# A change to a kernel

A Trainium2 kernel in raw Bass. Each change is traced through the code before it is run; then its result is given, and at the end why.

## The inputs

The reference program's inputs, by name, type and shape:

~~~text
L0_attn_x: float32 [8, 256, 128]
L0_attn_Wz: float32 [128, 128]
L0_attn_bz: float32 [128]
L0_attn_Wza: float32 [128, 128]
L0_attn_bza: float32 [128]
L0_attn_Wy: float32 [128, 128]
L0_attn_by: float32 [128]
L0_attn_Wya: float32 [128, 128]
L0_attn_bya: float32 [128]
L0_attn_norm_w: float32 [128]
L0_attn_lc_re: float32 [128]
L0_attn_lc_im: float32 [128]
L0_ffn_router_w: float32 [8, 128]
L0_ffn_rg: float32 [8, 128, 512]
L0_ffn_ru: float32 [8, 128, 512]
L0_ffn_rd: float32 [8, 512, 128]
L0_ffn_sg: float32 [128, 1024]
L0_ffn_su: float32 [128, 1024]
L0_ffn_sd: float32 [1024, 128]
L1_attn_W_attn: float32 [128, 384]
L1_attn_b_attn: float32 [384]
L1_attn_W_proj: float32 [128, 128]
L1_attn_b_proj: float32 [128]
L1_ffn_w1_w: float32 [512, 128]
L1_ffn_w1_s: float32 [512]
L1_ffn_w2_w: float32 [512, 128]
L1_ffn_w2_s: float32 [512]
L1_ffn_h1_w: float32 [512, 512]
L1_ffn_h1_s: float32 [512]
L1_ffn_h2_w: float32 [512, 512]
L1_ffn_h2_s: float32 [512]
L1_ffn_w3_w: float32 [128, 512]
L1_ffn_w3_s: float32 [128]
L2_attn_w_r: float32 [128, 128]
L2_attn_w_k: float32 [128, 128]
L2_attn_w_v: float32 [128, 128]
L2_attn_w_g: float32 [128, 128]
L2_attn_w_o: float32 [128, 128]
L2_attn_time_maa_k: float32 [128]
L2_attn_time_maa_v: float32 [128]
L2_attn_time_maa_r: float32 [128]
L2_attn_time_maa_g: float32 [128]
L2_attn_time_decay: float32 [16]
L2_attn_time_faaaa: float32 [16]
L2_attn_ln_g: float32 [128]
L2_attn_ln_b: float32 [128]
L2_ffn_wg_red: float32 [16, 128]
L2_ffn_wg: float32 [8, 16]
L2_ffn_w1: float32 [8, 128, 512]
L2_ffn_b1: float32 [8, 512]
L2_ffn_w2: float32 [8, 512, 128]
L2_ffn_b2: float32 [8, 128]
L3_attn_W: float32 [128, 384]
L3_ffn_w_gate: float32 [128, 8]
L3_ffn_w1: float32 [8, 128, 256]
L3_ffn_w3: float32 [8, 128, 256]
L3_ffn_w2: float32 [8, 256, 128]
~~~

## The kernel

This version passes the check below. Parts that the changes do not touch are left out, as marked.

~~~python
import math
from contextlib import ExitStack
import concourse.bass as bass
from concourse import mybir
F32 = mybir.dt.float32
BF16 = mybir.dt.bfloat16
I32 = mybir.dt.int32
U32 = mybir.dt.uint32
ALU = mybir.AluOpType
ACT = mybir.ActivationFunctionType
AX_X = mybir.AxisListType.X
P = 128
B, SEQ = 8, 256
N = B * SEQ
T = 512
NT = N // T
NTOK = N // P
# ... lines 18 to 20 left out
H, HD = 16, 8
# ... lines 22 to 48 left out
    at, out = 0, {}
# ... lines 50 to 56 left out
    def __init__(self, sem, names, turns=1, base=0):
        self.sem, self.names, self.base = sem, {n: k + 1 for k, n in enumerate(names)}, base
        self.per = len(names)
        self.end = base + turns * self.per
    def at(self, name, turn=0):
        return turn * self.per + (self.base + self.names[name])
    def turn_end(self, turn=0):
        return turn * self.per + (self.base + self.per)
def build(nc, d):
    ctx = ExitStack()
    with ctx:
        def sb(name, shape, dt=F32):
            return ctx.enter_context(nc.sbuf_tensor(name, shape, dt))
        def sem(name):
            return ctx.enter_context(nc.semaphore(name))
# ... lines 72 to 77 left out
        wa = sb("wa", [P, 15360])
        wb = sb("wb", [P, 5632])
        work = sb("work", [P, 19968])
        rt = work[:, 10240:11520].rearrange("p (a b) -> p a b", b=NTOK * E)
        ps = ctx.enter_context(nc.psum_tensor("ps", [P, 8, T], F32))
# ... lines 83 to 85 left out
        def col(name, k=0, rows=P):
            return cols[0:rows, COL_AT[name][0] + k:COL_AT[name][0] + k + 1]
        def colv(name, rows=P):
            a, n = COL_AT[name]
            return cols[0:rows, a:a + n]
        def tab(name, rows=P):
            a, n = TAB_AT[name]
            return tabs[0:rows, a:a + n]
# ... lines 94 to 97 left out
        identb, causalb, upto, onesb = [bft[:, k * P:(k + 1) * P] for k in range(4)]
        ident = tab("ident")
        def tile(ap, i):
            return ap[:, bass.ds(i * T, T)]
        def bank(k):
            return ps[:, k, :] if isinstance(k, int) else ps[:, bass.ds(k, 1), :].rearrange("p o t -> p (o t)")
# ... lines 104 to 115 left out
        def steps(key, names, turns=1, after=None):
            if after is None:
                s[key] = Steps(sem(key), names, turns, 1)
                started.append(s[key].sem)
            else:
                s[key] = Steps(s[after].sem, names, turns, s[after].end)
            return s[key]
# ... lines 123 to 284 left out
                eng.wait_ge(st.sem, st.at("hs", i))
# ... lines 286 to 310 left out
        Q = {k: rk[:, n, :] for n, k in enumerate(
# ... lines 312 to 325 left out
        yg = {L: nc.dram_tensor(f"yg{L}", (SLOTS[L] + P if L == 0 else NTILES[L] * P, P), F32, kind="Internal").ap()
# ... lines 327 to 331 left out
        GOT = {0: work[:, 14336:18432], 2: wa[:, 0:2048], 3: wa[:, 0:4096]}
# ... lines 333 to 362 left out
        TW = P + E
# ... lines 364 to 488 left out
                did(eng.tensor_tensor_scan(c["end"], one8[:, :], c["nt"], 0.0,
                                           ALU.mult, ALU.add), "end")
                did(eng.tensor_tensor(c["st"], c["end"], c["nt"], ALU.subtract), "st")
                did(eng.tensor_scalar(c["base"], c["st"], float(P), -1.0, ALU.mult, ALU.add), "base")
                ctmp = tile_ex[0:1, 0:MAX_TILES * E].rearrange("p (t e) -> p t e", e=E)
                did(eng.tensor_tensor(ctmp, c["end"][0:1, :].rearrange("p (o e) -> p o e", o=1)
                                      .broadcast_to([1, MAX_TILES, E]),
                                      tab("tiles", 1).rearrange("p (t o) -> p t o", o=1)
                                      .broadcast_to([1, MAX_TILES, E]),
                                      ALU.is_le), "cmp")
# ... lines 499 to 652 left out
        dve_names = []
# ... lines 654 to 747 left out
        T_BANK, Y_BANK = [0, 6, 7], [4, 5, 4]
# ... lines 749 to 754 left out
            steps(f"x{L}_dve", ["h0", "h1", "y0", "h2", "y1", "y2"] if L == 3
                  else ["r1", "k1", "y0", "r2", "k2", "y1", "y2"], TURNS[L])
# ... lines 757 to 812 left out
        def x_pe(L, eng):
# ... lines 814 to 825 left out
            def second(k, i, at):
# ... lines 827 to 830 left out
                for n in range(nb):
                    mm = eng.matmul(ps[:, Y_BANK[k], 0:P], x_h[k][:, n * P:(n + 1) * P],
# ... lines 833 to 870 left out
        def x_dve(L, eng):
# ... lines 872 to 892 left out
            def result(k, i, e):
                eng.wait_ge(sd[k], i * 16 + 1)
                eng.wait_ge(pe.sem, pe.at(f"y{k}", i))
                if L == 2:
                    eng.tensor_tensor(x_out[k], ps[:, Y_BANK[k], 0:P],
                                      wa[:, bass.ds(weights_at(L, e) + 2 * HID2, P)], ALU.add)\
# ... lines 899 to 902 left out
            for k, e in enumerate(experts_of(eng, 0)):
                fetch(k, 0, e)
            with eng.Fori(0, TURNS[L]) as i:
# ... lines 906 to 918 left out
                result(1, i, here[1])
                fetch(1, i + 1, ahead[1], i)
# ... lines 921 to 956 stand in the diff
        steps("p1_dve", ["q", "k", "qr", "kr", "qs", "ks"], NT, "p1_dve0")
        steps("p1_act", ["q1", "k1", "q2", "k2", "q3", "k3"], NT)
        steps("p1_act_v", ["v"], NT, "p1_act")
        def p1_pe(eng):
            st = s["p1_pe"]
            dz, dv = s["p1_dve0"], s["p1_dve"]
            eng.wait_ge(dz.sem, dz.at("kw"))
            with eng.Fori(0, NT) as i:
                eng.matmul(bank(i), mat("q1"), tile(xn, i), start=True, stop=True).then_inc(st.sem, 1)
                eng.matmul(bank(i + 4), mat("k1"), tile(xn, i), start=True, stop=True).then_inc(st.sem, 1)
            for i in range(NT):
                eng.wait_ge(dv.sem, dv.at("q", i))
                for t in range(4 * i, 4 * i + 4):
                    mm = eng.matmul(ps[:, i, (t % 4) * P:(t % 4 + 1) * P], xn[:, t * P:(t + 1) * P], mat("v1"),
                                    start=True, stop=True)
                mm.then_inc(s["p1_pe_v"].sem, 1)
            meet("pe", eng)
        def p1_act(eng):
            st, dv = s["p1_act"], s["p1_dve"]
            with eng.Fori(0, NT) as i:
                for n, src in enumerate(("", "r", "s")):
                    for m, t in (("q", q1), ("k", k1)):
                        eng.wait_ge(dv.sem, dv.at(m + src, i))
                        eng.activation(tile(parts1[m][n], i), tile(t, i), ACT.Copy).then_inc(st.sem, 1)
            pv = s["p1_pe_v"]
# ... lines 982 to 985 left out
        def p1_dve(eng):
            st, dz = s["p1_dve"], s["p1_dve0"]
            pe, ac = s["p1_pe"], s["p1_act"]
            for n, m in enumerate("qk"):
                w, b, bs_ = mat(m + "1"), col("b" + m), col(f"b{m}s")
                eng.tensor_tensor(rot[n], mat(m + "s1"), tab(f"sin{m}_row"), ALU.mult).then_inc(dz.sem, 1)
                eng.tensor_tensor(w, w, tab(f"cos{m}_row"), ALU.mult).then_inc(dz.sem, 1)
                eng.wait_ge(dz.sem, dz.at(m + "cos"))
                eng.tensor_tensor(w, w, rot[n], ALU.add).then_inc(dz.sem, 1)
                eng.tensor_scalar(bs_, bs_, tab("sin" + m), None, ALU.mult).then_inc(dz.sem, 1)
                eng.wait_ge(dz.sem, dz.at(m + "bs"))
                eng.scalar_tensor_tensor(out=b, in0=b, scalar=tab("cos" + m), in1=bs_, op0=ALU.mult, op1=ALU.add)\
                   .then_inc(dz.sem, 1)
            eng.wait_ge(dz.sem, dz.at("kb"))
            with eng.Fori(0, NT) as i:
                for m, t, k in (("q", q1, 0), ("k", k1, 4)):
                    eng.wait_ge(pe.sem, pe.at(m, i))
                    eng.tensor_scalar(tile(t, i), bank(i + k), col("b" + m), None, ALU.add).then_inc(st.sem, 1)
                for n in (1, 2):
                    for m, t in (("q", q1), ("k", k1)):
                        eng.wait_ge(ac.sem, ac.at(f"{m}{n}", i))
                        eng.tensor_tensor(tile(t, i), tile(t, i), tile(parts1[m][n - 1], i), ALU.subtract)\
# ... lines 1008 to 1024 stand in the diff
                        eng.wait_ge(ac.sem, ac.at(f"{m}{n + 1}", i))
                        out(m, n, n, i)
# ... lines 1027 to 1226 stand in the diff
                eng.scalar_tensor_tensor(out=tile(x, i), in0=bank(i + 4), scalar=col("bp"), in1=tile(x, i),
                                         op0=ALU.add, op1=ALU.add).then_inc(s["o1_dve2"].sem, 1)
            meet("dve", eng)
# ... lines 1230 to 1232 left out
        at = 0
        for nm, n in (("w1", 512), ("w2", 512), ("h1", 2048), ("h2", 2048), ("w3", 512)):
            tern[nm] = wb[:, at:at + n]
# ... lines 1236 to 1246 left out
        def g1_pe(eng):
# ... lines 1248 to 1259 left out
            for nm, src, key, akey in (("h1", ha, "g1_pe_b", "g1_act_b"), ("h2", hb, "g1_pe_c", "g1_act_c")):
                st, ac = s[key], s[akey]
                with eng.Fori(0, NT) as i:
# ... lines 1263 to 1267 left out
                    for o in range(4):
                        eng.wait_ge(ac.sem, i * ac.per + (ac.base - ac.per + o + 1))
                        for k in range(4):
                            mm = eng.matmul(bank(4 + o), tern[nm][:, k * 512 + o * P:k * 512 + (o + 1) * P],
# ... lines 1272 to 1274 left out
            with eng.Fori(0, NT) as i:
                eng.wait_ge(ac.sem, ac.turn_end(i))
                for k in range(4):
                    mm = eng.matmul(bank(i), tern["w3"][:, k * P:(k + 1) * P], tile(ha[k], i),
# ... lines 1279 to 1281 left out
        def g1_act(eng):
            st, pe, dv = s["g1_act_a"], s["g1_pe_a"], s["g1_dve_a"]
            eng.preload_act_table(ACT.Silu)
            with eng.Fori(0, NT) as i:
                for j in range(4):
# ... lines 1287 to 1291 left out
                    eng.activation(sgl[j % 2], bank(j % 2), ACT.Silu, scale=col("w1_s", j)).then_inc(st.sem, 1)
            eng.preload_act_table(ACT.Gelu)
            for key, pkey, dst, sc in (("g1_act_b", "g1_pe_b", hb, "h1_s"), ("g1_act_c", "g1_pe_c", ha, "h2_s")):
                st, pe = s[key], s[pkey]
                with eng.Fori(0, NT) as i:
                    for o in range(4):
                        eng.wait_ge(pe.sem, pe.at(f"o{o}", i))
                        eng.activation(tile(dst[o], i), bank(4 + o), ACT.Gelu, scale=col(sc, o)).then_inc(st.sem, 1)
            meet("act", eng)
        def g1_dve(eng):
            st, pe, ac = s["g1_dve_a"], s["g1_pe_a"], s["g1_act_a"]
            with eng.Fori(0, NT) as i:
                for j in range(4):
                    eng.wait_ge(pe.sem, pe.at(f"u{j}", i))
                    eng.wait_ge(ac.sem, ac.at(f"s{j}", i))
                    eng.scalar_tensor_tensor(out=tile(ha[j], i), in0=bank(2 + j % 2), scalar=col("w2_s", j),
                                             in1=sgl[j % 2], op0=ALU.mult, op1=ALU.mult).then_inc(st.sem, 1)
            st, pe = s["g1_dve_d"], s["g1_pe_d"]
            with eng.Fori(0, NT) as i:
                eng.wait_ge(pe.sem, pe.at("y", i))
                eng.scalar_tensor_tensor(out=tile(x, i), in0=bank(i), scalar=col("w3_s"), in1=tile(x, i),
                                         op0=ALU.mult, op1=ALU.add).then_inc(st.sem, 1)
            meet("dve", eng)
# ... lines 1315 to 1320 stand in the diff
        kw = wb[:, 0:1024]
        s0 = wb[:, 1024:2048]
        wkt = wb[:, 2048:2064]
# ... lines 1324 to 1328 left out
        steps("t2_act0", ["lam", "lamc", "wk", "wb"] + [f"d{h}" for h in range(H)])
# ... lines 1330 to 1365 left out
                eng.tensor_tensor(dh, dh, tab("before"), ALU.mult).then_inc(st.sem, 1)
# ... lines 1367 to 1371 left out
        def p2_pe(eng):
# ... lines 1373 to 1383 left out
            for t in range(NTOK):
                mm = eng.matmul(ps[:, 4 + t // 4, (t % 4) * P:(t % 4 + 1) * P], mix["v"][:, t * P:(t + 1) * P],
# ... lines 1386 to 1390 left out
            for b in range(B):
                mm = eng.matmul(ps[:, b // 4, (b % 4) * P:(b % 4 + 1) * P], mix["k"][:, b * SEQ:b * SEQ + P],
# ... lines 1393 to 1398 left out
            for b in range(B):
                mm = eng.matmul(ps[:, 2 + b // 4, (b % 4) * P:(b % 4 + 1) * P], kw[:, b * P:(b + 1) * P],
# ... lines 1401 to 1403 left out
        def p2_act(eng):
# ... lines 1405 to 1411 left out
            pv = s["p2_pe_v"]
# ... lines 1413 to 1459 left out
            def pack(b, a):
                for r in range(3):
                    rows = slice(r * 3 * HD, (r + 1) * 3 * HD)
                    for m, src in enumerate((pd2["r"][r:r + 3], pd2["k"][0:3])):
                        eng.dma_start(pk2[a][rows, m], src[:, :, bass.ds(b * SEQ, SEQ)]
                                      .rearrange("j (d h) t -> (j d) h t", h=H)).then_inc(s[f"c2_packed{a}"].sem, 16)
# ... lines 1466 to 1477 left out
                def S(a, n):
                    c, u = n // 4, n % 4
                    if n == 0:
                        eng.wait_ge(s[f"c2_packed{a}"].sem, i * 96 + 97)
                    if n >= 4:
                        eng.wait_ge(dv.sem, dv.at(f"{a}a{n - 4}", i))
                    elif a == 1:
                        eng.wait_ge(dv.sem, dv.at(f"0a{n + 4}", i))
                    else:
                        eng.wait_ge(dv.sem, i * dv.per + dv.base)
                    for h in range(4 * u, 4 * u + 4):
                        mm = eng.matmul(ps[:, n % 4, (h % 4) * P:(h % 4 + 1) * P],
                                        pk2[a][:, 1, h, c * P:(c + 1) * P], pk2[a][:, 0, h, c * P:(c + 1) * P],
                                        start=(h % 4 == 0), stop=(h % 4 == 3), skip_group_check=True)
                    mm.then_inc(st.sem, 1)
# ... lines 1493 to 1576 left out
                eng.matmul(bank(i), mat("o2"), tile(gn["c"], i), start=True, stop=True).then_inc(s["o2_pe3"].sem, 1)
# ... lines 1578 to 1689 left out
        def c3_act(lot, eng):
            st, dv, pe = s[f"c3{lot}_act"], s[f"c3{lot}_dve"], s[f"c3{lot}_pe"]
            eng.preload_act_table(ACT.Exp)
            with eng.Fori(0, TURNS3[lot]) as i:
# ... lines 1694 to 1697 left out
                for a in range(2):
                    eng.wait_ge(dv.sem, dv.at(f"{a}nb", i))
                    for c in range(2):
                        eng.activation(pr3[a][:, c * SEQ:(c + 1) * SEQ], ps[:, a, c * SEQ:(c + 1) * SEQ], ACT.Exp,
                                       bias=sm3[a][:, 2 + c:3 + c], scale=SC3,
                                       accum_out=sm3[a][:, 4 + c:5 + c]).then_inc(st.sem, 1)
# ... lines 1704 to 1740 left out
        def _(eng):
# ... lines 1742 to 1758 left out
            eng.dma_start(wa[:, :], d["w23"]).then_inc(ld_w23, 16)
# ... lines 1760 to 1768 left out
        def _(eng):
# ... lines 1770 to 1773 left out
            for k, v in enumerate(EPSV):
                eng.memset(epst[:, k:k + 1], v * DOWN)
            eng.memset(ones16[:, :], 1.0)
            eng.memset(one8[:, :], 1.0)
            eng.memset(epst[:, 4:5], 0.5 * math.log(DOWN)).then_inc(set_up, 1)
            scatter(0, eng)
# ... lines 1780 to 1788 stand in the diff
        @block.tensor
        def _(eng):
            eng.wait_ge(set_up, 1)
# ... lines 1792 to 1803 left out
            c1_pe(eng)
            o1_pe(eng)
# ... lines 1806 to 1821 left out
        def _(eng):
# ... lines 1823 to 1852 left out
        def _(eng):
# ... lines 1854 to 1933 left out
    bq, bk, bv = ba1[0:P], ba1[P:2 * P], ba1[2 * P:]
# ... lines 1935 to 1986 left out
~~~

## The check

Each version is built for the chip and then run in the instruction-level simulator with its race detector on. The run must end, and the outputs must be finite and agree with the reference within bounds. A version can fail by a data race, a semaphore race, a deadlock, NaN or inf, wrong values, a read of memory that it has not written, or a refusal by the build. The simulator fills memory that was never written with NaN and refuses most reads of bytes that still belong to an earlier tile.

## Change 1, to the kernel above

~~~diff
--- before.py
+++ after.py
@@ -921,36 +921,36 @@
                 fetch(2, i + 1, ahead[2], i)
                 result(2, i, here[2])
             meet("dve", eng)
-        VP = 16 * 136
         q1, k1, v1 = [work[:, k * N:(k + 1) * N] for k in range(3)]
-        y1 = q1
+        y1 = work[:, 6144:8192]
         PR = 9 * HD
-        qpk = [wa[0:PR, k * 4096:k * 4096 + 2048].bitcast(BF16).rearrange("p (h t) -> p h t", h=H) for k in range(2)]
-        kpk = [wa[0:PR, k * 4096 + 2048:(k + 1) * 4096].bitcast(BF16).rearrange("p (h t) -> p h t", h=H)
-               for k in range(2)]
-        vpad = [[work[:, 6144 + (2 * k + c) * VP:6144 + (2 * k + c + 1) * VP] for c in range(2)] for k in range(2)]
-        o = 6144 + 4 * VP
-        p0 = [work[:, o + k * 512:o + (k + 1) * 512] for k in range(2)]
-        o += 1024
-        p1 = [wa[:, 8192 + k * 1024:8192 + (k + 1) * 1024] for k in range(2)]
-        pT = [wa[:, 10240 + k * 384:10240 + (k + 1) * 384] for k in range(3)]
-        nmx = wa[:, 11392:11392 + 64]
-        den1 = wa[:, 11456:11456 + 64]
-        den_all = wa[:, 11520:11520 + 256]
-        rden_all = wa[:, 11776:11776 + 256]
-        rT = wa[0:16, 12032:12032 + 2048]
-        rot = [work[:, o + k * P:o + (k + 1) * P] for k in range(2)]
-        o += 2 * P
+        NM = 3
+        pack_mem = [wa[0:PR + NM, k * 4096:(k + 1) * 4096] for k in range(3)] + [work[0:PR + NM, 0:4096]]
+        qpk = [m[:, 0:2048].bitcast(BF16).rearrange("p (h t) -> p h t", h=H) for m in pack_mem]
+        kpk = [m[:, 2048:4096].bitcast(BF16).rearrange("p (h t) -> p h t", h=H) for m in pack_mem]
+        ones_rows = [m[64:PR + NM, 2048:4096].bitcast(BF16) for m in
+                     [wa[:, k * 4096:(k + 1) * 4096] for k in range(3)] + [work[:, 0:4096]]]
+        VPC = 48
+        vpad = [[wa[:, 12288 + (2 * k + c) * 768:12288 + (2 * k + c + 1) * 768] for c in range(2)] for k in range(2)]
+        pt0 = [work[:, 12288 + k * 1024:12288 + (k + 1) * 1024] for k in range(2)]
+        pt1 = [work[:, 14336 + k * 512:14336 + (k + 1) * 512] for k in range(2)]
+        ysb = work[:, 15360:15872]
+        ytok = [work[:, 15872 + k * 256:15872 + (k + 1) * 256] for k in range(2)]
+        nmx = [work[:, 16384 + k * 32:16384 + (k + 1) * 32] for k in range(2)]
+        nrest = work[:, 16448:16480]
+        rden = work[:, 16480:16512]
+        nparts = [work[:, 16512 + k * 48:16512 + (k + 1) * 48].bitcast(BF16) for k in range(2)]
+        mrow = [work[0:96, 16640 + k * 64:16640 + (k + 1) * 64].bitcast(BF16) for k in range(2)]
+        rot = [work[:, 18432 + k * P:18432 + (k + 1) * P] for k in range(2)]
         parts1 = {}
-        parts1["q"] = [work[:, 16384 + k * 1024:16384 + (k + 1) * 1024].bitcast(BF16) for k in range(3)]
-        parts1["k"] = [wa[:, 12288 + k * 1024:12288 + (k + 1) * 1024].bitcast(BF16) for k in range(3)]
+        parts1["q"] = [work[:, 6144 + k * 1024:6144 + (k + 1) * 1024].bitcast(BF16) for k in range(3)]
+        parts1["k"] = [work[:, 9216 + k * 1024:9216 + (k + 1) * 1024].bitcast(BF16) for k in range(3)]
         pd1 = {nm: nc.dram_tensor(f"parts1_{nm}", (n, HD, H, N), BF16, kind="Internal").ap()
                for nm, n in (("q", 5), ("k", 3))}
-        parts_out, v_zeroed = sem("parts_out"), sem("v_zeroed")
-        packed1 = [f"c1_packed{a}" for a in range(2)]
-        for nm in packed1:
-            steps(nm, ["l"])
-        assert o <= 19968
+        v_zeroed, ones_set = sem("v_zeroed"), sem("ones_set")
+        parts_out = [sem(f"parts_out{i}") for i in range(NT)]
+        packed1 = [sem(f"c1_packed{a}") for a in range(4)]
+        shifted1 = [sem(f"c1_shifted{a}") for a in range(4)]
         steps("p1_pe", ["q", "k"], NT)
         steps("p1_pe_v", ["v"], NTOK // 4, "p1_pe")
         steps("p1_dve0", [f"{m}{w}" for m in "qk" for w in ("sin", "cos", "w", "bs", "b")])
@@ -1008,17 +1008,26 @@
                            .then_inc(st.sem, 1)
             meet("dve", eng)
         def c1_sync(eng):
-            ac, pe = s["p1_act"], s["c1_pe"]
+            ac, pe, c1 = s["p1_act"], s["c1_pe"], s["c1_act"]
             def out(m, n, at, i):
                 eng.dma_start(pd1[m][at].rearrange("d h t -> h d t")[:, :, i * T:(i + 1) * T],
-                              parts1[m][n][:, i * T:(i + 1) * T]).then_inc(parts_out, 16)
-            def pack(b, a):
+                              parts1[m][n][:, i * T:(i + 1) * T]).then_inc(parts_out[i], 16)
+            def pack(b):
+                a = b % 4
+                eng.wait_ge(parts_out[b // 2], 16 * 8)
+                if b >= 4:
+                    eng.wait_ge(pe.sem, pe.at(f"C{b - 4}_3"))
                 for r in range(3):
                     rows = slice(r * 3 * HD, (r + 1) * 3 * HD)
-                    eng.dma_start(qpk[a][rows], pd1["q"][r:r + 3, :, :, bass.ds(b * SEQ, SEQ)]
-                                  .rearrange("j d h t -> (j d) h t")).then_inc(s[packed1[a]].sem, 16)
-                    eng.dma_start(kpk[a][rows], pd1["k"][0:3, :, :, bass.ds(b * SEQ, SEQ)]
-                                  .rearrange("j d h t -> (j d) h t")).then_inc(s[packed1[a]].sem, 16)
+                    eng.dma_start(qpk[a][rows], pd1["q"][r:r + 3, :, :, b * SEQ:(b + 1) * SEQ]
+                                  .rearrange("j d h t -> (j d) h t")).then_inc(packed1[a], 16)
+                    eng.dma_start(kpk[a][rows], pd1["k"][0:3, :, :, b * SEQ:(b + 1) * SEQ]
+                                  .rearrange("j d h t -> (j d) h t")).then_inc(packed1[a], 16)
+            def shift(b):
+                eng.wait_ge(c1.sem, c1.at(f"mrow{b}"))
+                for n in range(NM):
+                    eng.dma_start(qpk[b % 4][PR + n:PR + n + 1].rearrange("p h t -> p (h t)"),
+                                  mrow[b % 2][32 * n:32 * (n + 1), :]).then_inc(shifted1[b % 4], 16)
             for i in range(NT):
                 for n in range(3):
                     for m in "qk":
@@ -1027,200 +1036,299 @@
                         if m == "q" and n < 2:
                             out(m, n, n + 3, i)
                 if i == 0:
-                    eng.wait_ge(parts_out, 16 * 8)
-                    pack(0, 0)
-                    pack(1, 1)
-            eng.wait_ge(parts_out, 16 * 8 * NT)
-            with eng.Fori(0, B // 2 - 1) as i:
-                for a in range(2):
-                    eng.wait_ge(pe.sem, pe.at(f"{a}S11", i))
-                    pack(i * 2 + 2 + a, a)
-        def dve_names(a):
-            out = [f"{a}v0", f"{a}v1"]
-            out += [f"{a}mx{n}" for n in range(3)]
+                    eng.wait_ge(ones_set, 3)
+                    pack(0)
+                    pack(1)
+                if i == 1:
+                    pack(2)
+            eng.wait_ge(ones_set, 4)
+            pack(3)
+            shift(0)
+            for b in range(1, B):
+                shift(b)
+                if b + 3 < B:
+                    pack(b + 3)
+        def in_group(u):
+            return [8 * (u // 2) + u % 2 + 2 * j for j in range(4)]
+        def pe_names1():
+            out = [f"S0_{u}_{n}" for u in range(4) for n in range(3)]
             for u in range(4):
-                for h in range(4 * u, 4 * u + 4):
-                    out += [f"{a}c{h}"]
-                    if u < 3 and h % 4 != 1:
-                        out += [f"{a}mx{3 * (u + 1) + (0, None, 1, 2)[h % 4]}"]
-            return out + [f"{a}den"]
-        def pe_names1(a):
-            out = [f"{a}S{n}" for n in range(3)]
-            for h in range(H):
-                if h < 12 and h % 4 != 1:
-                    out += [f"{a}S{3 * (h // 4 + 1) + (0, None, 1, 2)[h % 4]}"]
-                out += [f"{a}T{h}"]
-                if h:
-                    out += [f"{a}Y{h - 1}"]
-            return out + [f"{a}Y{H - 1}"]
-        def act_names1(a):
+                out += [f"S1_{u}_{n}" for n in range(3)]
+                if u == 0:
+                    out += ["maxT0"]
+            for b in range(B + 1):
+                for u in range(4):
+                    if b < B:
+                        out += [f"A{b}_{u}", f"C{b}_{u}"]
+                    if b + 2 < B:
+                        out += [f"S{b + 2}_{u}_{n}" for n in range(3)]
+                    if u == 0 and b + 1 < B:
+                        out += [f"maxT{b + 1}"]
+                    if u == 1 and b:
+                        out += [f"yT{b - 1}"]
+                    if u == 2 and b:
+                        out += [f"yTT{b - 1}"]
+                    if u == 0 and b:
+                        out += [f"Y{b - 1}_3"]
+                    if u and b < B:
+                        out += [f"Y{b}_{u - 1}"]
+            return out
+        def dve_names1():
+            def m(b, u):
+                return [f"m{b}_{u}_{n}" for n in range(3)]
+            def split(b):
+                return [f"{w}{b}" for w in ("n0_", "rest_", "n1_", "n2_")]
             out = []
+            for b in range(2):
+                for u in range(4):
+                    out += m(b, u)
+                out += split(b)
+            for b in range(B + 1):
+                for u in range(4):
+                    if b + 2 < B:
+                        out += m(b + 2, u)
+                    if u == 1 and b:
+                        out += [f"rden{b - 1}", f"ytok{b - 1}"]
+                if b + 2 < B:
+                    out += split(b + 2)
+            return out
+        def act_names1():
+            out = ["mrow0"]
+            for b in range(B + 1):
+                for u in range(4):
+                    if b < B:
+                        out += [f"e{b}_{u}", f"f{b}_{u}"]
+                    if u == 0 and b + 1 < B:
+                        out += [f"mrow{b + 1}"]
+                    if u == 0 and b:
+                        out += [f"ysb{b - 1}"]
+                    if u == 2 and b:
+                        out += [f"y{b - 1}"]
+            return out
+        def pool_names1():
+            out = []
+            for b in range(B):
+                out += [f"v{b}_0", f"v{b}_1"]
+            return out
+        steps("c1_pe", pe_names1())
+        steps("c1_dve", dve_names1())
+        steps("c1_act", act_names1())
+        steps("c1_pool", pool_names1())
+        def c1_pe(eng):
+            st, dv, ac, pl = s["c1_pe"], s["c1_dve"], s["c1_act"], s["c1_pool"]
+            def scores(b, u):
+                qk, kk = qpk[b % 4][0:PR], kpk[b % 4][0:PR]
+                if u == 0:
+                    eng.wait_ge(packed1[b % 4], 96 * (b // 4 + 1))
+                hs = in_group(u)
+                for n in range(3):
+                    bk = ps[:, n, :]
+                    if (b, u) != (0, 0):
+                        eng.wait_ge(dv.sem, dv.at(f"m{b}_{u - 1}_{n}" if u else f"m{b - 1}_3_{n}"))
+                    if n == 0:
+                        eng.matmul(bk.rearrange("p (h k) -> p h k", h=4), identb,
+                                   causalb.rearrange("p (o k) -> p o k", o=1).broadcast_to([P, 4, P]),
+                                   start=True, stop=False, skip_group_check=True)
+                        for j, h in enumerate(hs):
+                            mm = eng.matmul(bk[:, j * P:(j + 1) * P], qk[:, h, 0:P], kk[:, h, 0:P],
+                                            start=False, stop=(j == 3), skip_group_check=True)
+                    else:
+                        o2 = bk.rearrange("p (h k) -> p h k", h=2)
+                        eng.matmul(o2[:, :, P:SEQ], identb,
+                                   causalb.rearrange("p (o k) -> p o k", o=1).broadcast_to([P, 2, P]),
+                                   start=True, stop=False, skip_group_check=True)
+                        for j, h in enumerate(hs[2 * n - 2:2 * n]):
+                            mm = eng.matmul(o2[:, j, :], qk[:, h, P:SEQ], kk[:, h, :],
+                                            start=False, stop=(j == 1), skip_group_check=True)
+                    mm.then_inc(st.sem, 1)
+            def turned(b, u):
+                qk, kk = qpk[b % 4], kpk[b % 4]
+                if u == 0:
+                    eng.wait_ge(shifted1[b % 4], 16 * NM * (b // 4 + 1))
+                before = f"{b}_{u - 1}" if u else f"{b - 1}_3"
+                if (b, u) != (0, 0):
+                    eng.wait_ge(ac.sem, ac.at("e" + before))
+                eyes = identb.rearrange("p (o q) -> p o q", o=1).broadcast_to([P, 4, P])
+                eng.matmul(ps[:, 3, :].rearrange("p (h q) -> p h q", h=4), causalb, eyes,
+                           start=True, stop=False, skip_group_check=True)
+                for c in range(2):
+                    for j, h in enumerate(in_group(u)):
+                        mm = eng.matmul(ps[:, 3 + c, j * P:(j + 1) * P], kk[:, h, 0:P], qk[:, h, c * P:(c + 1) * P],
+                                        start=(c == 1 and j == 0), stop=(j == 3), skip_group_check=True)
+                mm.then_inc(st.sem, 1)
+                if (b, u) != (0, 0):
+                    eng.wait_ge(ac.sem, ac.at("f" + before))
+                eng.matmul(ps[:, 5, :].rearrange("p (h q) -> p h q", h=4), causalb, eyes,
+                           start=True, stop=False, skip_group_check=True)
+                for j, h in enumerate(in_group(u)):
+                    mm = eng.matmul(ps[:, 5, j * P:(j + 1) * P], kk[:, h, P:SEQ], qk[:, h, P:SEQ],
+                                    start=False, stop=(j == 3), skip_group_check=True)
+                mm.then_inc(st.sem, 1)
+            def values(b, u):
+                if u == 0:
+                    eng.wait_ge(pl.sem, pl.at(f"v{b}_1"))
+                    if b:
+                        eng.wait_ge(ac.sem, ac.at(f"ysb{b - 1}"))
+                eng.wait_ge(ac.sem, ac.at(f"f{b}_{u}"))
+                at = u // 2 * SEQ
+                for c in range(2):
+                    for j in range(4):
+                        w = 96 * (4 * (u // 2) + j) + 32 * (u % 2)
+                        rows = slice(32 * j, 32 * (j + 1))
+                        if c == 0:
+                            mm = eng.matmul(ps[rows, 6, at:at + SEQ], vpad[b % 2][0][:, w:w + 32],
+                                            pt0[u % 2][:, j * SEQ:(j + 1) * SEQ],
+                                            start=(u % 2 == 0), stop=False, skip_group_check=True)
+                        else:
+                            mm = eng.matmul(ps[rows, 6, at + P:at + SEQ], vpad[b % 2][1][:, w:w + 32],
+                                            pt1[u % 2][:, j * P:(j + 1) * P],
+                                            start=False, stop=(u % 2 == 1), skip_group_check=True)
+                mm.then_inc(st.sem, 1)
+            def turn_max(b):
+                eng.wait_ge(dv.sem, dv.at(f"n2_{b}"))
+                if b >= 2:
+                    eng.wait_ge(ac.sem, ac.at(f"mrow{b - 1}"))
+                if b >= 3:
+                    eng.wait_ge(ac.sem, ac.at(f"y{b - 3}"))
+                eng.transpose(ps[0:96, 7, 0:64].bitcast(BF16), nparts[b % 2], identb).then_inc(st.sem, 1)
+            def turn_out(b):
+                eng.wait_ge(ac.sem, ac.at(f"ysb{b}"))
+                if b + 2 < B:
+                    eng.wait_ge(ac.sem, ac.at(f"mrow{b + 2}"))
+                for c in range(2):
+                    for g in range(2):
+                        mm = eng.transpose(ps[:, 7, c * SEQ + g * P:c * SEQ + (g + 1) * P],
+                                           ysb[:, g * SEQ + c * P:g * SEQ + (c + 1) * P], ident)
+                mm.then_inc(st.sem, 1)
+            def turn_back(b):
+                eng.wait_ge(dv.sem, dv.at(f"ytok{b}"))
+                for c in range(2):
+                    mm = eng.transpose(ps[:, 7, c * P:(c + 1) * P], ytok[b % 2][:, c * P:(c + 1) * P], ident)
+                mm.then_inc(st.sem, 1)
             for u in range(4):
-                out += [f"{a}e0_{h}" for h in range(4 * u, 4 * u + 4)] + [f"{a}e1_{h}" for h in range(4 * u, 4 * u + 4)]
-            return out + [f"{a}y"]
-        steps("c1_dve", dve_names(0) + dve_names(1), B // 2)
-        steps("c1_pe", pe_names1(0) + pe_names1(1), B // 2)
-        steps("c1_act", act_names1(0) + act_names1(1), B // 2)
-        def c1_pe(eng):
-            st, dv, ac = s["c1_pe"], s["c1_dve"], s["c1_act"]
-            with eng.Fori(0, B // 2) as i:
-                for a in range(2):
-                    pk = s[packed1[a]].sem
-                    def S(n):
-                        u, w = n // 3, n % 3
-                        bk = ps[:, n % 4, :]
-                        if n == 0:
-                            eng.wait_ge(pk, i * 96 + 97)
-                        if n >= 4:
-                            m = n - 4
-                            hl = 4 * (m // 3) + (3 if m % 3 == 0 else 2 * (m % 3) - 1)
-                            eng.wait_ge(ac.sem, ac.at(f"{a}e{0 if m % 3 == 0 else 1}_{hl}", i))
-                        if w == 0:
-                            eng.matmul(bk.rearrange("p (h k) -> p h k", h=4), identb,
-                                       causalb.rearrange("p (o k) -> p o k", o=1).broadcast_to([P, 4, P]),
-                                       start=True, stop=False, skip_group_check=True)
-                            for h in range(4 * u, 4 * u + 4):
-                                mm = eng.matmul(bk[:, (h % 4) * P:(h % 4 + 1) * P], qpk[a][:, h, 0:P],
-                                                kpk[a][:, h, 0:P], start=False, stop=(h % 4 == 3),
-                                                skip_group_check=True)
-                        else:
-                            h0 = 4 * u + 2 * (w - 1)
-                            o2 = bk.rearrange("p (h k) -> p h k", h=2)
-                            eng.matmul(o2[:, :, P:SEQ], identb,
-                                       causalb.rearrange("p (o k) -> p o k", o=1).broadcast_to([P, 2, P]),
-                                       start=True, stop=False, skip_group_check=True)
-                            for h in (h0, h0 + 1):
-                                mm = eng.matmul(o2[:, h - h0, :], qpk[a][:, h, P:SEQ], kpk[a][:, h, :],
-                                                start=False, stop=(h > h0), skip_group_check=True)
-                        mm.then_inc(st.sem, 1)
-                    def tr(h):
-                        u = h // 4
-                        eng.wait_ge(ac.sem, ac.at(f"{a}e1_{h}", i))
-                        if h >= 2:
-                            eng.wait_ge(dv.sem, dv.at(f"{a}c{h - 2}", i))
-                        pp0 = p0[u % 2][:, (h % 4) * P:(h % 4 + 1) * P]
-                        pp1 = p1[u % 2][:, (h % 4) * SEQ:(h % 4 + 1) * SEQ]
-                        bk = ps[:, 4 + h % 2, :]
-                        eng.transpose(bk[:, 0:P], pp0, ident)
-                        eng.transpose(bk[:, P:2 * P], pp1[:, 0:P], ident)
-                        eng.transpose(bk[:, 2 * P:3 * P], pp1[:, P:SEQ], ident).then_inc(st.sem, 1)
-                    def pv(h):
-                        eng.wait_ge(dv.sem, dv.at(f"{a}c{h}", i))
-                        if h == 0 and a == 0:
-                            eng.wait_ge(ac.sem, i * ac.per + ac.base)
-                        yy = ps[:, 6 + a, 0:SEQ]
-                        eng.matmul(yy, vpad[a][0][:, h * P:(h + 1) * P], pT[h % 3][:, 0:SEQ],
-                                   start=(h == 0), stop=False, skip_group_check=True)
-                        eng.matmul(yy[:, P:SEQ], vpad[a][1][:, h * P:(h + 1) * P], pT[h % 3][:, SEQ:SEQ + P],
-                                   start=False, stop=(h == H - 1), skip_group_check=True).then_inc(st.sem, 1)
-                    for n in range(3):
-                        S(n)
-                    for h in range(H):
-                        if h < 12 and h % 4 != 1:
-                            S(3 * (h // 4 + 1) + (0, None, 1, 2)[h % 4])
-                        tr(h)
-                        if h:
-                            pv(h - 1)
-                    pv(H - 1)
+                scores(0, u)
+            for u in range(4):
+                scores(1, u)
+                if u == 0:
+                    turn_max(0)
+            for b in range(B + 1):
+                for u in range(4):
+                    if b < B:
+                        turned(b, u)
+                    if b + 2 < B:
+                        scores(b + 2, u)
+                    if u == 0 and b + 1 < B:
+                        turn_max(b + 1)
+                    if u == 1 and b:
+                        turn_out(b - 1)
+                    if u == 2 and b:
+                        turn_back(b - 1)
+                    if u == 0 and b:
+                        values(b - 1, 3)
+                    if u and b < B:
+                        values(b, u - 1)
             meet("pe", eng)
         def c1_act(eng):
-            st, pe, dv = s["c1_act"], s["c1_pe"], s["c1_dve"]
+            st, pe, pl = s["c1_act"], s["c1_pe"], s["c1_pool"]
             eng.preload_act_table(ACT.Exp)
-            with eng.Fori(0, B // 2) as i:
-                for a in range(2):
-                    for u in range(4):
-                        for h in range(4 * u, 4 * u + 4):
-                            n = 3 * u
-                            if h == 4 * u:
-                                eng.wait_ge(dv.sem, dv.at(f"{a}mx{n}", i))
-                                if u >= 2:
-                                    eng.wait_ge(pe.sem, pe.at(f"{a}T{4 * u - 5}", i))
-                            eng.activation(p0[u % 2][:, (h % 4) * P:(h % 4 + 1) * P],
-                                           ps[:, n % 4, (h % 4) * P:(h % 4 + 1) * P], ACT.Exp,
-                                           bias=nmx[:, 32 * a + h:32 * a + h + 1],
-                                           accum_out=den1[:, 32 * a + h:32 * a + h + 1]).then_inc(st.sem, 1)
-                        for h in range(4 * u, 4 * u + 4):
-                            n = 3 * u + 1 + (h % 4) // 2
-                            if h % 2 == 0:
-                                eng.wait_ge(dv.sem, dv.at(f"{a}mx{n}", i))
-                            eng.activation(p1[u % 2][:, (h % 4) * SEQ:(h % 4 + 1) * SEQ],
-                                           ps[:, n % 4, (h % 2) * SEQ:(h % 2 + 1) * SEQ], ACT.Exp,
-                                           bias=nmx[:, 32 * a + 16 + h:32 * a + 17 + h],
-                                           accum_out=den1[:, 32 * a + 16 + h:32 * a + 17 + h]).then_inc(st.sem, 1)
-                    eng.wait_ge(pe.sem, pe.at(f"{a}Y{H - 1}", i))
-                    eng.activation(y1[:, bass.ds((i * 2 + a) * SEQ, SEQ)], ps[:, 6 + a, 0:SEQ], ACT.Copy)\
-                       .then_inc(st.sem, 1)
+            def max_row(b):
+                eng.wait_ge(pe.sem, pe.at(f"maxT{b}"))
+                if b >= 2:
+                    eng.wait_ge(shifted1[(b - 2) % 4], 16 * NM * ((b - 2) // 4 + 1))
+                eng.activation(mrow[b % 2], ps[0:96, 7, 0:64].bitcast(BF16), ACT.Copy).then_inc(st.sem, 1)
+            max_row(0)
+            for b in range(B + 1):
+                for u in range(4):
+                    if b < B:
+                        eng.wait_ge(pe.sem, pe.at(f"A{b}_{u}"))
+                        if b or u >= 2:
+                            eng.wait_ge(pe.sem, pe.at(f"Y{b}_{u - 2}" if u >= 2 else f"Y{b - 1}_{u + 2}"))
+                        eng.activation(pt0[u % 2].rearrange("p (j c q) -> p c j q", j=4, c=2),
+                                       ps[:, 3:5, :].rearrange("p c (j q) -> p c j q", j=4), ACT.Exp)\
+                           .then_inc(st.sem, 1)
+                        eng.wait_ge(pe.sem, pe.at(f"C{b}_{u}"))
+                        eng.activation(pt1[u % 2], ps[:, 5, :], ACT.Exp).then_inc(st.sem, 1)
+                    if u == 0 and b + 1 < B:
+                        max_row(b + 1)
+                    if u == 0 and b:
+                        eng.wait_ge(pe.sem, pe.at(f"Y{b - 1}_3"))
+                        if b >= 2:
+                            eng.wait_ge(pe.sem, pe.at(f"yT{b - 2}"))
+                        eng.activation(ysb, ps[:, 6, :], ACT.Copy).then_inc(st.sem, 1)
+                    if u == 2 and b:
+                        eng.wait_ge(pe.sem, pe.at(f"yTT{b - 1}"))
+                        eng.activation(y1[:, (b - 1) * SEQ:b * SEQ], ps[:, 7, 0:SEQ], ACT.Identity, bias=col("bv"))\
+                           .then_inc(st.sem, 1)
             meet("act", eng)
         def c1_dve(eng):
             st, pe, ac = s["c1_dve"], s["c1_pe"], s["c1_act"]
-            eng.wait_ge(v_zeroed, 4)
-            with eng.Fori(0, B // 2) as i:
-                for a in range(2):
-                    b = i * 2 + a
-                    for c in range(2):
-                        eng.tensor_copy(vpad[a][c].rearrange("p (h c) -> p h c", c=136)[:, :, 0:HD],
-                                        v1[:, bass.ds(b * SEQ + c * P, P)].rearrange("p (h c) -> p h c", c=HD))\
+            def maxima(b, u):
+                h0 = in_group(u)[0]
+                for n in range(3):
+                    eng.wait_ge(pe.sem, pe.at(f"S{b}_{u}_{n}"))
+                    if n == 0:
+                        eng.tensor_reduce(nmx[b % 2][:, 2 * h0:2 * h0 + 13:4],
+                                          ps[:, n, :].rearrange("p (h k) -> p h k", h=4), AX_X, ALU.max,
+                                          negate=True).then_inc(st.sem, 1)
+                    else:
+                        at = 2 * h0 + 1 + 8 * (n - 1)
+                        eng.tensor_reduce(nmx[b % 2][:, at:at + 5:4],
+                                          ps[:, n, :].rearrange("p (h k) -> p h k", h=2), AX_X, ALU.max,
+                                          negate=True).then_inc(st.sem, 1)
+            def split(b):
+                m, parts = nmx[b % 2], nparts[b % 2]
+                eng.wait_ge(st.sem, st.at(f"m{b}_3_2"))
+                if b >= 2:
+                    eng.wait_ge(pe.sem, pe.at(f"maxT{b - 2}"))
+                eng.tensor_copy(parts[:, 0:32], m).then_inc(st.sem, 1)
+                eng.wait_ge(st.sem, st.at(f"n0_{b}"))
+                eng.tensor_tensor(nrest, m, parts[:, 0:32], ALU.subtract).then_inc(st.sem, 1)
+                eng.wait_ge(st.sem, st.at(f"rest_{b}"))
+                eng.tensor_copy(parts[:, 32:64], nrest).then_inc(st.sem, 1)
+                eng.wait_ge(st.sem, st.at(f"n1_{b}"))
+                eng.tensor_tensor(parts[:, 64:96], nrest, parts[:, 32:64], ALU.subtract).then_inc(st.sem, 1)
+            for b in range(2):
+                for u in range(4):
+                    maxima(b, u)
+                split(b)
+            for b in range(B + 1):
+                for u in range(4):
+                    if b + 2 < B:
+                        maxima(b + 2, u)
+                    if u == 1 and b:
+                        out = ps[:, 7, :].rearrange("p (h c) -> p h c", c=16)
+                        eng.wait_ge(pe.sem, pe.at(f"yT{b - 1}"))
+                        eng.reciprocal(rden.rearrange("p (h o) -> p h o", o=1), out[:, :, HD:HD + 1])\
                            .then_inc(st.sem, 1)
-                    def mx(n):
-                        u, w = n // 3, n % 3
-                        eng.wait_ge(pe.sem, pe.at(f"{a}S{n}", i))
-                        if w == 0:
-                            eng.tensor_reduce(nmx[:, 32 * a + 4 * u:32 * a + 4 * u + 4],
-                                              ps[:, n % 4, :].rearrange("p (h k) -> p h k", h=4), AX_X, ALU.max,
-                                              negate=True).then_inc(st.sem, 1)
-                        else:
-                            h0 = 32 * a + 16 + 4 * u + 2 * (w - 1)
-                            eng.tensor_reduce(nmx[:, h0:h0 + 2], ps[:, n % 4, :].rearrange("p (h k) -> p h k", h=2),
-                                              AX_X, ALU.max, negate=True).then_inc(st.sem, 1)
-                    for n in range(3):
-                        mx(n)
-                    for h in range(H):
-                        eng.wait_ge(pe.sem, pe.at(f"{a}T{h}", i))
-                        if h >= 3:
-                            eng.wait_ge(pe.sem, pe.at(f"{a}Y{h - 3}", i))
-                        eng.tensor_copy(pT[h % 3], ps[:, 4 + h % 2, 0:3 * P]).then_inc(st.sem, 1)
-                        if h < 12 and h % 4 != 1:
-                            mx(3 * (h // 4 + 1) + (0, None, 1, 2)[h % 4])
-                    eng.wait_ge(ac.sem, ac.at(f"{a}e1_{H - 1}", i))
-                    eng.tensor_copy(den_all[:, bass.ds(b * 32, 32)], den1[:, 32 * a:32 * a + 32])\
-                       .then_inc(st.sem, 1)
+                        eng.wait_ge(st.sem, st.at(f"rden{b - 1}"))
+                        if b >= 3:
+                            eng.wait_ge(pe.sem, pe.at(f"yTT{b - 3}"))
+                        eng.tensor_tensor(ytok[(b - 1) % 2].rearrange("p (h c) -> p h c", c=HD), out[:, :, 0:HD],
+                                          rden.rearrange("p (h o) -> p h o", o=1).broadcast_to([P, 32, HD]),
+                                          ALU.mult).then_inc(st.sem, 1)
+                if b + 2 < B:
+                    split(b + 2)
             meet("dve", eng)
-        steps("o1_dve0", ["rden", "rT"])
-        steps("o1_dve", ["y", "yb"], NT, "o1_dve0")
-        steps("o1_dve2", ["x"], NT, "o1_dve")
-        steps("o1_pe0", ["rT"])
-        steps("o1_pe", ["bc"], NT, "o1_pe0")
-        steps("o1_pe2", ["o"], NT, "o1_pe")
+        def c1_pool(eng):
+            st, pe = s["c1_pool"], s["c1_pe"]
+            for b in range(B):
+                if b == 0:
+                    eng.wait_ge(s["p1_act_v"].sem, s["p1_act_v"].end)
+                    eng.wait_ge(v_zeroed, 8)
+                if b >= 2:
+                    eng.wait_ge(pe.sem, pe.at(f"Y{b - 2}_3"))
+                for c in range(2):
+                    eng.tensor_copy(vpad[b % 2][c].rearrange("p (h c) -> p h c", c=VPC)[:, :, 0:HD],
+                                    v1[:, b * SEQ + c * P:b * SEQ + (c + 1) * P]
+                                    .rearrange("p (h c) -> p h c", c=HD)).then_inc(st.sem, 1)
+        steps("o1_dve2", ["x"], NT)
+        steps("o1_pe2", ["o"], NT)
         def o1_pe(eng):
-            dz = s["o1_dve0"]
-            eng.wait_ge(dz.sem, dz.at("rden"))
-            for t in range(NTOK):
-                mm = eng.transpose(ps[0:16, 4 + t // 4, (t % 4) * P:(t % 4 + 1) * P],
-                                   rden_all[:, t * H:(t + 1) * H], ident)
-            mm.then_inc(s["o1_pe0"].sem, 1)
-            eng.wait_ge(dz.sem, dz.at("rT"))
-            with eng.Fori(0, NT) as i:
-                eng.matmul(bank(i), tab("sel16", 16), tile(rT, i), start=True, stop=True)\
-                   .then_inc(s["o1_pe"].sem, 1)
-            with eng.Fori(0, NT) as i:
-                q = s["o1_dve"]
-                eng.wait_ge(q.sem, q.at("yb", i))
+            with eng.Fori(0, NT) as i:
                 eng.matmul(bank(i + 4), mat("p1"), tile(y1, i), start=True, stop=True)\
                    .then_inc(s["o1_pe2"].sem, 1)
             meet("pe", eng)
         def o1_dve(eng):
-            dz = s["o1_dve0"]
-            eng.reciprocal(rden_all, den_all).then_inc(dz.sem, 1)
-            q = s["o1_pe0"]
-            eng.wait_ge(q.sem, q.at("rT"))
-            eng.tensor_copy(rT, ps[0:16, 4:8, :].rearrange("p a t -> p (a t)")).then_inc(dz.sem, 1)
-            st = s["o1_dve"]
-            with eng.Fori(0, NT) as i:
-                q = s["o1_pe"]
-                eng.wait_ge(q.sem, q.at("bc", i))
-                eng.tensor_tensor(tile(y1, i), tile(y1, i), bank(i), ALU.mult).then_inc(st.sem, 1)
-                eng.wait_ge(st.sem, st.at("y", i))
-                eng.tensor_scalar(tile(y1, i), tile(y1, i), col("bv"), None, ALU.add).then_inc(st.sem, 1)
             with eng.Fori(0, NT) as i:
                 q = s["o1_pe2"]
                 eng.wait_ge(q.sem, q.at("o", i))
@@ -1315,6 +1423,7 @@
         r2, k2, v2 = [work[:, k * N:(k + 1) * N] for k in range(3)]
         pk2 = [mem[0:PR, :].bitcast(BF16).rearrange("p (m h t) -> p m h t", m=2, h=H)
                for mem in (work[:, 6144:10240], wa[:, 2048:6144])]
+        VP = H * 136
         vp2 = [work[:, 10240 + c * VP:10240 + (c + 1) * VP] for c in range(2)]
         decay = work[:, 14592:14592 + 2048]
         aT = [work[:, 16896 + k * 512:16896 + (k + 1) * 512] for k in range(3)]
@@ -1780,9 +1889,23 @@
             gather(0, eng)
             for n in met:
                 eng.wait_ge(met[n], PHASES.index("b0") + 2)
+            for m in ones_rows[0:3]:
+                eng.memset(m, 1.0).then_inc(ones_set, 1)
+            eng.wait_ge(ones_set, 3)
             for k in range(2):
                 for c in range(2):
                     eng.memset(vpad[k][c], 0.0).then_inc(v_zeroed, 1)
+            eng.wait_ge(v_zeroed, 4)
+            for k in range(2):
+                for c in range(2):
+                    eng.memset(vpad[k][c].rearrange("p (h c) -> p h c", c=VPC)[:, :, HD:HD + 1], 1.0)\
+                       .then_inc(v_zeroed, 1)
+            eng.wait_ge(v_zeroed, 8)
+            eng.wait_ge(s["p1_dve"].sem, s["p1_dve"].end)
+            eng.wait_ge(s["p1_act"].sem, s["p1_act"].end)
+            eng.memset(ones_rows[3], 1.0).then_inc(ones_set, 1)
+            eng.wait_ge(ones_set, 4)
+            c1_pool(eng)
             for L in (2, 3):
                 scatter(L, eng)
                 gather(L, eng)
~~~

### Trace

1. Hunks, in order.
- Layout: q/k pack slots go from two to four (`pack_mem`: three in wa 0:12288, one in work 0:4096) with 75 rows. `vpad` moves to wa 12288:15360, `y1` to work 6144:8192, `parts1` to work 6144:12288. New `pt0`, `pt1`, `ysb`, `ytok`, `nmx`, `nparts`, `mrow` lie in work 12288:16768, `rot` at 18432.
- Semaphores: `parts_out` ×4, `packed1` ×4, `shifted1` ×4, `ones_set`.
- `c1_sync`: new `pack(b)`, `shift(b)`. `c1_pe/act/dve` are rewritten and unrolled; `c1_pool` is new.
- `o1`: the denominator work and bias go. `VP` is redefined for phase 2. Pool adds ones rows, vpad ones and `c1_pool`.

2. Space. wa: 3·4096 = 12288, plus 4·768 = 3072, gives 15360, exactly its width. work: `pt0` ends at 14336, `pt1` 15360, `ysb` 15872, `ytok` 16384, `nmx` 16448, `nrest` 16480, `rden` 16512, `nparts` 16608, `mrow` 16640:16768. Two overlaps are deliberate: slot 3 on q1/k1, and `y1` on `parts1["q"]`. Both need ordering.

3. Slot 3. Pool waits for `s["p1_dve"].end` and `s["p1_act"].end` before memsetting rows 64:75 of work 2048:4096. Sync waits `ones_set` 4 before `pack(3)`. The last q1/k1 readers are p1 ACT and DVE, so both are finished. v1 at 4096:6144 is untouched.

4. Does `y1` overwrite parts still being sent out? y(b), b<4, covers work 6144+256b, which is bf16 tile i=b of q part 0. y(0) and y(1) follow `packed1` for batches 0 and 2, hence `parts_out[0]` and `[1]`. y(2) follows scores(4) (`parts_out[2]`). y(3) needs yTT3, issued at b=4,u=2 after scores(6,0), whose pack waited `parts_out[3]`. Later y's touch part 1, all sent by then. Each `parts_out[i]` takes 8 DMAs, 128, matching `16 * 8`.

5. Ones rows. Memset covers 64:75 of the k half; the packs then rewrite 64:72 after `ones_set` 3. Rows 72:75 stay 1.0 through every repack, since packs write 0:72 only. `scores` uses `[0:PR]`, so the shift DMA into q rows 72:75 is disjoint from it.

6. Pack and shift counts. Six DMAs give 96; waits are 96 then 192. pack(4) waits C0_3, which PE passes only after its 96 wait, so increments do not mix. `shifted1` is 48 then 96; shift(4) follows pack(4) in sync order, so q rows 72:75 are no longer read. max_row(2) waits shifted1[0] ≥ 48 before overwriting mrow[0]; max_row(6) waits 96.

7. Max layout. in_group(0) = 0,2,4,6. n=0 writes nmx columns 0,4,8,12 (2h); n=1 writes 1,5; n=2 writes 9,13 (2h+1). For u=3, h0=9: slices end at 31 and 32, within 32. Transposed, row 32n+2h+c holds 128 queries; 32 such rows are 4096 elements, and the destination row (h t) index h·256+c·128+q is the same order. Source [32,128] and destination [1,4096] differ in shape but agree in count; whether the builder insists on equal shapes is not shown. The bf16 PSUM transpose has 128 even, contiguous elements from a bank start, which the PSUM page of the Trainium skill allows.

8. Turned scores. lhsT=`causalb` with identity as moving gives causal[q,k] at [k,q], correct. Banks 3 and 5 start with the mask. Bank 4 starts at c=1,j=0; later j find cleared bits and overwrite. Three bf16 parts of −max times 1.0 supply the exponent shift.

9. values. Window w = 384(u//2)+96j+32(u%2). Even u: w=48h, so v lands in rows 0:8 and one in row 8. Odd u: w=48h−16, so v is at 16:24, one at 24. The last window ends at 736<768. u=0 starts, u=1 accumulates into set bits. u=2's start clears bits for columns 0:256 too; could that lose data? The Trainium skill's PSUM page says `first_mm` clears bits, not data, and nothing adds to those columns again until the next batch starts. The four j groups are in different quadrants at legal starts 0/32/64/96. All 128 rows are defined because vpad gaps are zero.

10. Output. yT column c·256+g·128+32j+16s+d equals c·256+16h+d, matching `(h c)`, c=16; the denominator is index 8. ytok is c·128+8h+d, transposed back to channel by query; Identity adds bv after division, equivalent to the old order.

11. Bank 7. maxT1 after mrow0: turned(0,0) waits shifted1[0], which follows mrow0. maxT(b+1) waits mrow(b) and y(b−2). yT(b−1) waits ysb(b−1) and mrow(b+1). At b=7 and 8 no mrow wait exists, but ysb6 and ysb7 follow y5 and y6 on ACT, whose queue is in order with increments on completion. yTT waits ytok, after both DVE reads. Bank 6: values(b,0) waits ysb(b−1). Banks 0–2 wait the matching m; banks 3,4 wait e; bank 5 waits f.

12. Buffer reuse. e{b}_u waits Y two groups back (pt0, and pt1 after it). ysb waits yT(b−2); ytok waits yTT(b−3); nparts waits maxT(b−2). DVE read-after-write: split waits on m, n0, rest, n1; reciprocal is waited before the multiply. rden's reuse at b=8 is ordered through ytok6 → yTT6 → yT7.

13. Deadlock? Prologue: PE scores(1,0), then maxT0 needs n2_0, before DVE's maxima(1,0). b=0: turned(0,0) needs shift(0), needs mrow0, needs maxT0. Middle b=3: e3_0 needs Y2_2 (issued b=2,u=3); e3_1 needs Y2_3 (b=3,u=0); scores(5,0) needs pack(5), which needs C1_3. shift(3) follows pack(5), not pack(6). Last b=8: Y7_3, ysb7, yT7, ytok7, yTT7, y7. No cycle. Name lists match code order for all engines, maxT0 inside S1 included.

14. vpad. Zeroed (4), ones after waiting 4, copies after 8 and p1_act_v end; refills wait Y(b−2)_3 and PE waits v{b}_1. Closed.

15. o1. PE now reads `y1` with only `meet` between. The old DVE read ACT's `y1` likewise through `meet`, whose body is left out. Other readers of wa 8192:12288 during p1, and starting of the new `c1_pool` step semaphore, also lie in unseen lines; `steps` appends it to `started`, as for others.

16. Weighing: no fault follows from the printed lines. The riskiest new access is ACT's `y1` write over the outgoing parts, closed by `eng.wait_ge(parts_out[b // 2], 16 * 8)` through `packed1` and PE order. Residual risk is the reshaping shift DMA and unseen wa use. The forecast is a pass.

Verdict before the run: it passes the check (chance of passing: 80 in 100).

### Result

The version passed the check. It also gave the right result on a Trainium2 chip.

## Why change 1 passed

A near version failed with a data race:

~~~text
RaceCondition: Serialization hazard (Pool instruction with Q7 core 0 writing SBUF partitions 64-79 then Pool instruction with Q7 core 4 writing SBUF partitions 64-79): the earlier instruction is Pool instruction #79 and engine Pool is only synchronized with Pool instructions through #12 when the current instruction issues; two Q7 cores both reading, or both writing, the same 16 SBUF partitions at the same time can corrupt data and hang the Pool engine (seen on trn2 hardware). Make the Pool engine wait for the earlier instruction's completion before it issues the current one.
Earlier instruction:
[cut]
~~~

From that version to this one (the hunks that bear on the fault; 5 others are left out):

~~~diff
--- before.py
+++ after.py
@@ -1898,4 +1892,5 @@
             for m in ones_rows[0:3]:
                 eng.memset(m, 1.0).then_inc(ones_set, 1)
+            eng.wait_ge(ones_set, 3)
             for k in range(2):
                 for c in range(2):
@@ -1906,7 +1901,9 @@
                     eng.memset(vpad[k][c].rearrange("p (h c) -> p h c", c=VPC)[:, :, HD:HD + 1], 1.0)\
                        .then_inc(v_zeroed, 1)
+            eng.wait_ge(v_zeroed, 8)
             eng.wait_ge(s["p1_dve"].sem, s["p1_dve"].end)
             eng.wait_ge(s["p1_act"].sem, s["p1_act"].end)
             eng.memset(ones_rows[3], 1.0).then_inc(ones_set, 1)
+            eng.wait_ge(ones_set, 4)
             c1_pool(eng)
             for L in (2, 3):
~~~

The easiest break was on Pool. `ones_rows` begins at partition 64, so in `eng.memset(m, 1.0)` core 0 writes 64-74. `vpad` begins at partition 0, so in its memsets core 4 writes 64-79. The columns are disjoint, but the 16-partition group is shared. The rule comes from the message: two Q7 cores both writing the same 16 partitions at once can corrupt data and hang Pool. The GPSIMD page adds that consecutive Pool instructions are no barrier between cores.

The near version lacked `eng.wait_ge(ones_set, 3)` between the three ones memsets and `eng.memset(vpad[k][c], 0.0)`. Its message, core 0 then core 4, both writing 64-79, fits that handover. The pair is likely this one, since Pool was synchronized only through #12. The handover from `ones_rows[3]` to the copies of `c1_pool` has the same core order and is now closed by `eng.wait_ge(ones_set, 4)`. The opposite handover, `vpad` ones to `ones_rows[3]`, is closed by `eng.wait_ge(v_zeroed, 8)`. Neither of those two missing waits has a run of its own: not run.

The trace in hindsight. The forecast was right. Steps 4 and 6 carry the new DMA and buffer ordering, and their counts (128, 96/192, 48/96) recount correctly.

The Pool hazard was never traced. Steps 5 and 14 cover data order and reuse only; neither maps cores onto a start at partition 64.

False: step 16, "The riskiest new access is ACT's `y1` write". The riskiest handover is Pool's between operands starting at 64 and at 0, closed by `eng.wait_ge(ones_set, 3)`, `eng.wait_ge(v_zeroed, 8)` and `eng.wait_ge(ones_set, 4)`.

Step 15 rested on left-out lines, step 7 left the [32,128] to [1,4096] DMA open. The pass shows that the build accepts that DMA and that the checker found no race in the unseen `wa` use, `meet` or the start of the Pool semaphore.

To carry over. When a change adds Pool compute instructions whose operands start at different partitions, map the Q7 cores from each start.
